# A change to a kernel

A Trainium2 kernel in raw Bass. Each change is traced through the code before it is run; then its result is given, and at the end why.

## The inputs

The reference program's inputs, by name, type and shape:

~~~text
x: float32 [6250, 256]
src: int32 [206250]
dst: int32 [206250]
L0_gnn_W: float32 [256, 256]
L0_gnn_att_src: float32 [8, 32]
L0_gnn_att_dst: float32 [8, 32]
L0_gnn_bias: float32 [256]
L0_gnn_ln_scale: float32 [256]
L0_gnn_ln_bias: float32 [256]
L0_ffn_router_w1: float32 [256, 128]
L0_ffn_router_b1: float32 [128]
L0_ffn_router_w2: float32 [128, 6]
L0_ffn_router_b2: float32 [6]
L0_ffn_expert_w1: float32 [6, 256, 256]
L0_ffn_expert_b1: float32 [6, 256]
L0_ffn_expert_w2: float32 [6, 256, 256]
L0_ffn_expert_b2: float32 [6, 256]
L0_ffn_expert_w3: float32 [6, 256, 256]
L0_ffn_expert_b3: float32 [6, 256]
~~~

## The kernel

This version passes the check below. Parts that the changes do not touch are left out, as marked.

~~~python
from contextlib import ExitStack
import concourse.bass as bass
from concourse import mybir
ALU = mybir.AluOpType
ACT = mybir.ActivationFunctionType
AX = mybir.AxisListType
F32 = mybir.dt.float32
BF16 = mybir.dt.bfloat16
I32 = mybir.dt.int32
U32 = mybir.dt.uint32
P = 128
N = 6250
NE = 206250
D = 256
H = 8
C = D // H
HC = C + 1
ROW = H * HC
NW = -(-N // P)
NPAD = NW * P
EPP = -(-NE // P)
IT = 4
IE = IT * P
GI = 4
GT = GI * IT
HG = GT // 2
NG_MIN = -(-(NE // IE + NW) // GI)
TRIPS = -(-(NG_MIN - 3) // 3)
NG = 3 * TRIPS + 3
NI = NG * GI
LE = NI * IE
NX = 6
RH = 128
BIG = 1e30
SLOPE = 0.2
EPS = 1e-5
TG = 7
NTG = NW // TG
TOK = TG * P
HT = TOK // 2
class Links:
    def __init__(self, engine, sem):
        self.engine, self.sem, self.n, self.trip, self.per_trip = engine, sem, 0, None, 0
    def mark(self, ins):
        ins.then_inc(self.sem, 1)
        self.n += 1
        return self.n if self.trip is None else self.trip * self.per_trip + self.n
    def need(self, mark):
        self.engine.wait_ge(self.sem, mark)
    def link(self, ins):
        self.need(self.mark(ins))
    def enter(self, trip, per_trip):
        self.n -= per_trip
        self.trip, self.per_trip, self.start = trip, per_trip, self.n
    def leave(self, trips):
        assert self.n - self.start == self.per_trip, (self.n - self.start, self.per_trip)
        self.n += self.per_trip * trips
        self.trip = None
def at_least(engine, sem, value):
    if not (isinstance(value, int) and value <= 0):
        engine.wait_ge(sem, value)
def turn(trip, k):
    return 3 * trip + k, trip + k // 3, k % 3
def build(nc, io):
    with ExitStack() as ctx:
        def sb(name, shape, dt=F32):
            return ctx.enter_context(nc.sbuf_tensor(name, shape, dt))
        def ps(name, shape):
            return ctx.enter_context(nc.psum_tensor(name, shape, F32))
        def sem(name):
            return ctx.enter_context(nc.semaphore(name))
        x_d, src_d, dst_d = io["x"], io["src"], io["dst"]
        out_d = io["out"]
        rows_d = nc.dram_tensor("rows_d", (NPAD, ROW), F32).ap()
        adst_d = nc.dram_tensor("adst_d", (NPAD, H), F32).ap()
        xn_d = nc.dram_tensor("xn_d", (NPAD, D), F32).ap()
        sums_d = nc.dram_tensor("sums_d", (NI * P, ROW), F32).ap()
        arena = sb("arena", [P, 3 * GT * ROW])
        X = arena[:, 0:NW * D].rearrange("p (t d) -> p t d", t=NW)
        G = arena[:, :].rearrange("p (b t c) -> p b t c", b=3, t=GT)
        slot = lambda i, k: GI * k + i
        S = sb("S", [P, 3, GT, P])
        S16 = sb("S16", [P, 3, GT, P], BF16)
        ST16 = sb("ST16", [P, GT, P], BF16)
        ident = sb("ident", [P, P])
        ident16 = sb("ident16", [P, P], BF16)
        ones = sb("ones", [P, P])
        lane = sb("lane", [P, P])
        lane16 = sb("lane16", [P, P], BF16)
        lane_p = sb("lane_p", [P, 1])
        item_end = sb("item_end", [P, GT])
        winb = sb("winb", [P, NI])
        reset = sb("reset", [P, NI])
        table = sb("table", [1, NI, 2], I32)
        sums_idx = sb("sums_idx", [P, NW], U32)
# ... lines 96 to 99 left out
        thr_p = sb("thr_p", [NW + 1, 1])
        below = sb("below", [P, NW + 1])
        rowno = sb("rowno", [NW + 1, 1])
        rowno_u = sb("rowno_u", [NW + 1, 1], U32)
        found = S[0:NW + 1, 0, :, :].rearrange("p t e -> p (t e)")[:, 0:EPP].bitcast(I32)
        less = S[0:NW + 1, 1, :, :].rearrange("p t e -> p (t e)")[:, 0:EPP]
        cnt = sb("cnt", [NW + 1, 1])
        wst = sb("wst", [NW + 1, 1])
        diffm = sb("diffm", [NW + 1, NW])
        before = sb("before", [NW, NW])
        tailc = sb("tailc", [NW, 1])
        nit_i = sb("nit_i", [NW, 2], I32)
        nit = sb("nit", [NW, 1])
        i0 = sb("i0", [NW, 1])
        i1 = sb("i1", [NW, 1])
        i1t = sb("i1t", [NW, 1])
        dcol = sb("dcol", [NW, 1])
        diagl = sb("diagl", [NW, NW])
        iota_i = sb("iota_i", [NW, NI])
        ge = sb("ge", [NW, NI])
        oneh = sb("oneh", [NW, NI])
        w128 = sb("w128", [NW, P])
# ... lines 122 to 126 left out
        stat = sb("stat", [P, TG, 6])
        mv = sb("mv", [P, 2, TG, 2])
        sd = sb("sd", [P, 2, TG])
        rs = sb("rs", [P, 2, TG])
# ... lines 131 to 135 left out
        xn_s = [o.rearrange("p (t d) -> p t d", t=TG)
                for o in (flat_S16[:, 0:TG * D], flat_S[:, 3 * GT * P - TG * D:3 * GT * P])]
# ... lines 138 to 140 left out
        spread = sb("spread", [GT, IT, GI * H])
        spread16 = sb("spread16", [GT, IT, GI * H], BF16)
        gap = sb("gap", [GI * H, 3, IE])
        F = sb("F", [GI * H, IE])
# ... lines 145 to 152 left out
        M = sb("M", [P, GI + 1, H])
# ... lines 154 to 156 left out
        R = sb("R", [P, 3, GI + 1, 2 * H])
# ... lines 158 to 161 left out
        df = sb("df", [P, GT, H])
        scaled = sb("scaled", [P, ROW])
        acc = sb("acc", [P, 3, GI, ROW])
        b0 = ps("b0", [P, 512])
        b1 = ps("b1", [P, 512])
        b2 = ps("b2", [P, 512])
        b3 = ps("b3", [P, 512])
        b4 = ps("b4", [P, 512])
        b5 = ps("b5", [P, 512])
        b6 = ps("b6", [P, 512])
        b7 = ps("b7", [P, 512])
# ... lines 173 to 182 left out
        s_apart = sem("s_apart")
        s_last = sem("s_last")
        s_w = sem("s_w")
        s_x = sem("s_x")
        s_v = sem("s_v")
        s_below = sem("s_below")
        s_rowcnt = sem("s_rowcnt")
        s_rowno = sem("s_rowno")
        s_row = sem("s_row")
        s_wst = sem("s_wst")
        s_wcnt = sem("s_wcnt")
        s_nit = sem("s_nit")
        s_i0 = sem("s_i0")
        s_diagl = sem("s_diagl")
        s_lists = sem("s_lists")
        s_items = sem("s_items")
# ... lines 199 to 236 left out
        def carve(space, at, *shape):
            n = 1
            for q in shape:
                n *= q
            names = " ".join("abcd"[:len(shape)])
            sizes = {"abcd"[i]: q for i, q in enumerate(shape[:-1])}
            return space[:, at:at + n].rearrange(f"p ({names}) -> p {names}", **sizes), at + n
# ... lines 244 to 258 left out
        EB = sb("EB", [P, 2, NX, 2])
        RB2 = sb("RB2", [P, NX])
        VEC = sb("VEC", [P, 3, D])
# ... lines 262 to 311 left out
        NLAY = 2 + NX * 8
        NCOMB = TG * (NX + 1)
        def apart(engine):
            engine.sem_inc(s_apart, 1)
        def rows_stored(engine):
            engine.wait_ge(s_hst[0], 48 * (NTG // 2 + 1))
            engine.wait_ge(s_hst[1], 48 * (NTG // 2))
        x_t = x_d.rearrange("(t p) d -> p t d", p=P)
        block = ctx.enter_context(nc.Block())
        @block.sync
        def _(sp):
            dst_pp = dst_d[0:P * EPP].rearrange("(p e) -> p e", p=P)
            with nc.allow_non_contiguous_dma(reason="one number per partition"):
                sp.dma_start(last_i[:, :], dst_pp[:, EPP - 1:EPP]).then_inc(s_last, 16)
            sp.dma_start(W_s[:, :, :], io["W"].rearrange("(c p) n -> p c n", p=P)).then_inc(s_w, 16)
            for n, a in enumerate((io["att_src"], io["att_dst"])):
                sp.dma_start(att[:, n, :], a.rearrange("h c -> (h c)").partition_broadcast(P)).then_inc(s_w, 16)
            for t in range(0, NW, 7):
                sp.dma_start(X[:, t:t + 7, :], x_t[:, t:t + 7, :]).then_inc(s_x, 16)
            for tile, dram in zip((EW1, EW2, EW3), (io["ew1"], io["ew2"], io["ew3"])):
                sp.dma_start(tile[:, :, :, :], dram.rearrange("e (c p) n -> p e c n", p=P)).then_inc(s_ew, 16)
            sp.dma_start(RW1[:, :, :], io["rw1"].rearrange("(c p) n -> p c n", p=P)).then_inc(s_ew, 16)
# ... lines 334 to 341 left out
            for n, dram in enumerate((io["bias"], io["ln_scale"], io["ln_bias"])):
                sp.dma_start(VEC[:, n, :], dram.partition_broadcast(P)).then_inc(s_ew, 16)
            def store_rows(g, b):
                sp.wait_ge(s_hrow, TG * (g + 1))
                tiles = lambda dram: dram[bass.ds(g * TOK, TOK), :].rearrange("(t p) c -> p t c", p=P)
                sp.dma_start(tiles(rows_d), hrow[b][:, :, 0:ROW]).then_inc(s_hst[b], 16)
                sp.dma_start(tiles(adst_d), hrow[b][:, :, ROW:ROW + H]).then_inc(s_hst[b], 16)
                sp.dma_start(tiles(xn_d), xn_s[b][:, :, :]).then_inc(s_hst[b], 16)
            for g in range(3):
                store_rows(g, g % 2)
            with sp.Fori(1, NTG // 2) as trip:
                for k in (1, 2):
                    store_rows(2 * trip + k, k % 2)
            rows_stored(sp)
            sp.wait_ge(s_items, 1)
            def load_edges(j, q, b):
                at_least(sp, s_cast, j - 2)
                for i in range(GI):
                    start = sp.value_load(table[0:1, bass.ds(GI * j + i, 1), 0], min_val=0, max_val=LE - IE)
                    sp.dma_start(erow[IT * i:IT * i + IT, b, 0:P],
                                 src_d[bass.ds(start, IE)].rearrange("(k e) -> k e", k=IT)).then_inc(s_eld[b], 16)
                    d = dst_d[bass.ds(start, IE + 2)]
                    sp.dma_start(erow[IT * i:IT * i + IT, b, P:2 * P + 2],
                                 bass.AP(d.tensor, d.offset, [[P, IT], [1, P + 2]])).then_inc(s_eld[b], 16)
            def load_nodes(j, q, b):
                at_least(sp, s_ex, j - 2)
                for i in range(GI):
                    node = sp.value_load(table[0:1, bass.ds(GI * j + i, 1), 1], min_val=0, max_val=NPAD - P)
                    sp.dma_start(R[:, b, 1 + i, 0:H], adst_d[bass.ds(node, P), :]).then_inc(s_nld[b], 16)
            for k in range(6):
                load_edges(*turn(0, k))
                if k:
                    load_nodes(*turn(0, k - 1))
            with sp.Fori(2, NG // 3) as trip:
                for k in range(3):
                    load_edges(*turn(trip, k))
# ... lines 378 to 380 left out
            def load_node_group(g):
                at_least(sp, s_tp4, 4 * g)
                nodes = bass.ds(g * TOK, TOK)
                for n, dram in enumerate((x_d, xn_d)):
                    sp.dma_start(XL[:, n, :, :], dram[nodes, :].rearrange("(t p) d -> p t d", p=P)).then_inc(s_xl, 16)
            def store_nodes(g, b):
                sp.wait_ge(s_comb, NCOMB * (g + 1))
                sp.dma_start(out_d[bass.ds(g * TOK, TOK), :].rearrange("(t p) d -> p t d", p=P),
                             X1[:, b, :, :]).then_inc(s_out[b], 16)
# ... lines 390 to 393 left out
            with sp.Fori(1, (NTG - 1) // 2) as trip:
                for b in range(2):
                    load_node_group(2 * trip + b + 1)
                    store_nodes(2 * trip + b, b)
            sp.wait_ge(s_comb, NCOMB * NTG)
            first, full = (NTG - 1) * TOK, N // P - (NTG - 1) * TG
            sp.dma_start(out_d[first:first + full * P, :].rearrange("(t p) d -> p t d", p=P),
# ... lines 401 to 405 left out
        def _(pool):
            iota = lambda o, pat, m: pool.iota(o, pattern=pat, base=0, channel_multiplier=m,
                                               allow_small_or_imprecise_dtypes=True)
            pool.memset(ident[:, :], 0.0).then_inc(s_ld, 1)
            pool.memset(diffm[:, :], 0.0).then_inc(s_ld, 1)
            pool.memset(before[:, :], 1.0).then_inc(s_ld, 1)
            pool.memset(tailc[:, :], 0.0).then_inc(s_ld, 1)
            pool.memset(item_end[:, :], 0.0).then_inc(s_ld, 1)
            pool.memset(spread[:, :, :], -BIG).then_inc(s_ld, 1)
            pool.memset(ones[:, :], 1.0).then_inc(s_const, 1)
            pool.memset(eps[:, :], EPS).then_inc(s_const, 1)
            iota(thr[:, :], [[P, NW + 1]], 0).then_inc(s_const, 1)
            iota(thr_p[:, :], [[0, 1]], P).then_inc(s_const, 1)
            iota(lane[:, :], [[1, P]], 0).then_inc(s_const, 1)
            iota(lane_p[:, :], [[0, 1]], 1).then_inc(s_const, 1)
            iota(iota_i[:, :], [[1, NI]], 0).then_inc(s_const, 1)
            iota(w128[:, :], [[0, P]], P).then_inc(s_const, 1)
            iota(expert[:, :, :], [[0, TG], [1, NX]], 0).then_inc(s_const, 1)
            pool.memset(prob[:, :, :], -1.0).then_inc(s_const, 1)
            def select(m, pat, base, mult, op, fill):
                return pool.affine_select(out=m, in_=m, compare_op=op, fill=fill, base=base,
                                          pattern=pat, channel_multiplier=mult)
            pool.wait_ge(s_ld, 6)
            select(ident[:, :], [[-1, P]], 0, 1, ALU.not_equal, 1.0).then_inc(s_const, 1)
            select(before[:, :], [[1, NW]], 0, -1, ALU.is_gt, 0.0).then_inc(s_const, 1)
            select(tailc[:, :], [[0, 1]], -(NW - 1), 1, ALU.not_equal, 1e6).then_inc(s_const, 1)
            select(spread[:, :, :].rearrange("p k (i h) -> p k i h", i=GI), [[-1, IT], [-IT, GI], [0, H]], 0, 1,
                   ALU.is_equal, 0.0).then_inc(s_const, 1)
            e = item_end[:, :].rearrange("p (i k) -> p i k", k=IT)
            select(e, [[0, GI], [1, IT]], -(IT - 1 + P - 1), 1, ALU.not_equal, 1.0).then_inc(s_const, 1)
            select(diffm[:, :], [[-1, NW]], 0, 1, ALU.not_equal, -1.0).then_inc(s_ld, 1)
            pool.wait_ge(s_ld, 7)
            select(diffm[:, :], [[-1, NW]], -1, 1, ALU.not_equal, 1.0).then_inc(s_const, 1)
            pool.wait_ge(s_rowno, 1)
            dst_pp = dst_d[0:P * EPP].rearrange("(p e) -> p e", p=P)
            pool.indirect_dma_start(found, None, dst_pp,
                                    bass.IndirectOffsetOnAxis(ap=rowno_u[:, 0:1], axis=0)).then_inc(s_row, 16)
            rows_stored(pool)
            def gather(j, q, b):
                pool.wait_ge(s_gidx, j + 1)
                for t in range(GT):
                    if t % IT == 0:
                        at_least(pool, s_pm, GI * (j - 3) + t // IT + 1)
                        apart(pool)
                    pool.indirect_dma_start(G[:, b, slot(t // IT, t % IT), :], None, rows_d,
                                            bass.IndirectOffsetOnAxis(ap=gidx[:, b, t:t + 1], axis=0)
                                            ).then_inc(s_gath[b], 16)
            for k in range(3):
                gather(*turn(0, k))
            with pool.Fori(1, NG // 3) as trip:
                for k in range(3):
                    gather(*turn(trip, k))
            for b in range(3):
                pool.wait_ge(s_sums[b], 16 * (NG // 3))
            for g in range(NTG):
                at_least(pool, s_smfree, g)
                for t in range(TG):
                    pool.indirect_dma_start(SM[:, t, :], None, sums_d,
                                            bass.IndirectOffsetOnAxis(ap=sums_idx[:, TG * g + t:TG * g + t + 1],
                                                                      axis=0)).then_inc(s_sm, 16)
        @block.vector
        def _(dve):
# ... lines 468 to 470 left out
            v.link(dve.tensor_copy(last[:, :], last_i[:, :]))
            dve.tensor_scalar(below[:, :], thr[:, :], last[:, 0:1], None, ALU.is_gt).then_inc(s_below, 1)
            dve.wait_ge(s_rowcnt, 1)
            v.link(dve.tensor_scalar(rowno[:, :], b0[0:NW + 1, 0:1], float(P - 1), None, ALU.min))
            dve.tensor_copy(rowno_u[:, :], rowno[:, :]).then_inc(s_rowno, 1)
            dve.wait_ge(s_row, 16)
            v.link(dve.tensor_scalar(less, found, thr_p[:, 0:1], None, ALU.is_lt))
            v.link(dve.tensor_reduce(cnt[:, :], less, AX.X, ALU.add))
            v.link(dve.scalar_tensor_tensor(out=wst[:, :], in0=rowno[:, :], scalar=float(EPP), in1=cnt[:, :],
                                            op0=ALU.mult, op1=ALU.add))
            dve.tensor_scalar(wst[:, :], wst[:, :], -1.0, None, ALU.add).then_inc(s_wst, 1)
            dve.wait_ge(s_wcnt, 1)
            v.link(dve.tensor_scalar(nit_i[:, 0:1], b1[0:NW, 0:1], float(IE - 1), None, ALU.add))
            v.link(dve.tensor_scalar(nit_i[:, 1:2], nit_i[:, 0:1], IE.bit_length() - 1, None,
                                     ALU.arith_shift_right))
            dve.tensor_scalar(nit[:, :], nit_i[:, 1:2], 1.0, None, ALU.max).then_inc(s_nit, 1)
            dve.wait_ge(s_i0, 1)
            v.link(dve.tensor_copy(i0[:, :], b2[0:NW, 0:1]))
            v.link(dve.tensor_tensor(i1t[:, :], i0[:, :], nit[:, :], ALU.add))
            v.link(dve.tensor_tensor(i1[:, :], i1t[:, :], tailc[:, :], ALU.add))
            v.link(dve.tensor_scalar(ge[:, :], iota_i[:, :], i0[:, 0:1], None, ALU.is_ge))
            v.link(dve.scalar_tensor_tensor(out=oneh[:, :], in0=iota_i[:, :], scalar=i1[:, 0:1], in1=ge[:, :],
                                            op0=ALU.is_lt, op1=ALU.mult))
            v.link(dve.scalar_tensor_tensor(out=dcol[:, :], in0=i0[:, :], scalar=-float(IE), in1=wst[0:NW, :],
                                            op0=ALU.mult, op1=ALU.add))
            v.link(dve.tensor_scalar(i1t[:, :], i1[:, :], float(NI), -1.0, ALU.min, ALU.add))
            dve.tensor_scalar(diagl[:, :], ident[0:NW, 0:NW], i1t[:, 0:1], None, ALU.mult).then_inc(s_diagl, 1)
            dve.wait_ge(s_lists, 1)
            v.link(dve.tensor_copy(winb[:, :], b3[:, 0:NI]))
            dve.tensor_copy(table[0:1, :, 1], winb[0:1, :])
            dve.scalar_tensor_tensor(out=table[0:1, :, 0], in0=iota_i[0:1, :], scalar=float(IE),
                                     in1=b4[0:1, 0:NI], op0=ALU.mult, op1=ALU.add).then_inc(s_items, 1)
            v.link(dve.memset(reset[:, 0:1], -BIG))
            v.link(dve.tensor_tensor(reset[:, 1:NI], winb[:, 1:NI], winb[:, 0:NI - 1], ALU.not_equal))
            v.link(dve.tensor_scalar(reset[:, 1:NI], reset[:, 1:NI], -BIG, None, ALU.mult))
            v.link(dve.tensor_scalar(sums_idx[:, :], b5[:, 0:NW], float(P), lane_p[:, 0:1], ALU.mult, ALU.add))
            dve.wait_ge(s_w, 48)
            for c in range(2):
                for n in range(2):
# ... lines 510 to 513 left out
                v.link(dve.tensor_copy(heads[:, :, 0:C], W_s[:, c, :].rearrange("p (h c) -> p h c", h=H)))
                v.link(dve.tensor_copy(heads[:, :, C], wa[:, c, 0, :]))
                dve.tensor_copy(Wcat[:, c, ROW:ROW + H], wa[:, c, 1, :]).then_inc(s_wcat, 1)
            dve.wait_ge(s_x, 16 * NTG)
            def node_group(g, b, used):
                xg = X[:, bass.ds(g * TG, TG), :]
                for t in range(TG):
                    one = dve.bn_stats(stat[:, t, :], xg[:, t, :])
                v.link(one)
                apart(dve)
                for t in range(TG):
                    one = dve.bn_aggr(mv[:, b, t, :], stat[:, t, :])
                one.then_inc(s_var, 1)
                dve.wait_ge(s_sd, g + 1)
                v.link(dve.reciprocal(rs[:, b, :], sd[:, b, :]))
                at_least(dve, s_hst[b], 48 * used)
                for t in range(TG + 1):
                    if t < TG:
                        dve.tensor_scalar(xn_s[b][:, t, :], xg[:, t, :], mv[:, b, t, 0:1], rs[:, b, t:t + 1],
                                          ALU.subtract, ALU.mult).then_inc(s_xn, 1)
                    if t:
                        n = TG * g + t - 1
                        dve.wait_ge(s_xtp, n + 1)
                        at_least(dve, s_hp, n - 1)
                        odd = (b + t - 1) % 2
                        dve.tensor_copy(xnT[:, odd, :, :], (b0, b3)[odd][:, 0:D].rearrange("p (c e) -> p c e", c=2)
                                        ).then_inc(s_xt, 1)
            for g in range(3):
                node_group(g, g % 2, g // 2)
            with dve.Fori(1, NTG // 2) as trip:
                v.enter(trip, 4)
                for k in (1, 2):
                    node_group(2 * trip + k, k % 2, trip + k // 2)
                v.leave(NTG // 2 - 1)
            rows_stored(dve)
            dve.tensor_copy(ident16[:, :], ident[:, :])
            dve.tensor_copy(spread16[:, :, :], spread[:, :, :])
            v.link(dve.tensor_copy(lane16[:, :], lane[:, :]))
            v.link(dve.memset(acc[:, 2, GI - 1, :], 0.0))
            v.link(dve.memset(M[:, GI, :], -BIG))
            v.link(dve.memset(R[:, 2, GI, H:2 * H], 0.0))
            def prepare(j, q, b):
                dve.wait_ge(s_cast, j + 1)
                dve.tensor_tensor(opens[:, :], erowf[:, P:2 * P + 1], erowf[:, P + 1:2 * P + 2],
                                  ALU.not_equal).then_inc(s_rend, 1)
            def place(j, q, b):
                dve.wait_ge(s_idxp, j + 1)
                dve.tensor_copy(gidx[:, b, :], idx_ps[:, 0, :]).then_inc(s_gidx, 1)
                items = bass.ds(GI * j, GI)
                dve.tensor_tensor(dloc[:, b, :].rearrange("p (i k) -> p i k", k=IT),
                                         idx_ps[:, 1, :].rearrange("p (i k) -> p i k", k=IT),
                                         winb[:, items].unsqueeze(2).to_broadcast([P, GI, IT]), ALU.subtract)
            def place_ends(j, q, b):
                dve.wait_ge(s_idxp, j + 1)
                dve.tensor_tensor(isend[:, b, :], end_ps, item_end[:, :], ALU.max).then_inc(s_prep, 1)
            def one_hot(j, q, b):
                dve.wait_ge(s_prep, j + 1)
                at_least(dve, s_pm, GI * (j - 2))
                dve.tensor_tensor(S16[:, b, :, :], dloc[:, b, :].unsqueeze(2).to_broadcast([P, GT, P]),
                                  lane16[:, :].unsqueeze(1).to_broadcast([P, GT, P]), ALU.is_equal).then_inc(s_S, 1)
            def scan(j, q, b):
                dve.wait_ge(s_gap, j + 1)
                dve.wait_ge(s_sT, j + 1)
                dve.tensor_tensor_scan(F[:, :], gap[:, b, :], b0[0:GI * H, :], -BIG, ALU.add, ALU.max).then_inc(s_scan, 1)
            def ends(j, q, b, between):
                part = lambda n: Fe16[:, :, n * H:(n + 1) * H]
# ... lines 580 to 631 left out
            def logits(j, q, b, between=lambda n: None):
# ... lines 633 to 643 left out
                v.need(one)
                dve.tensor_scalar(df[:, :, :], df[:, :, :], 0.0, None, ALU.min).then_inc(s_df, 1)
            def message(j, q, b, i):
                dve.wait_ge(s_wt, j + 1)
                g = G[:, b, i:GT:GI, :].rearrange("p t (h c) -> p t h c", h=H)
                dve.tensor_tensor(g[:, :, :, 0:C], g[:, :, :, 0:C], g[:, :, :, C:HC].to_broadcast([P, IT, H, C]),
                                  ALU.mult).then_inc(s_msg, 1)
            def rescale(j, q, b, i):
                dve.wait_ge(s_alpha, j + 1)
                if i == 0:
                    at_least(dve, s_sums[b], 16 * q)
                at_least(dve, s_acc, GI * j + i)
                old = acc[:, (b + 2) % 3, GI - 1, :] if i == 0 else acc[:, b, i - 1, :]
                return v.mark(dve.tensor_tensor(scaled[:, :].rearrange("p (h c) -> p h c", h=H),
                                                old.rearrange("p (h c) -> p h c", h=H),
                                                alpha[:, b, i, :].unsqueeze(2).to_broadcast([P, H, HC]), ALU.mult))
            def add(j, q, b, i, one):
                v.need(one)
                dve.wait_ge(s_pm, GI * j + i + 1)
                dve.tensor_tensor(acc[:, b, i, :], scaled[:, :], sum_bank(i), ALU.add).then_inc(s_acc, 1)
            def accumulate(j, q, b, i):
                add(j, q, b, i, rescale(j, q, b, i))
            for k in range(2):
                prepare(*turn(0, k))
                place(*turn(0, k))
                place_ends(*turn(0, k))
            one_hot(*turn(0, 0))
            def body(trip, k, back=True, prep=True, ahead=True):
                now, ago, following = turn(trip, k), turn(trip, k - 1), turn(trip, k + 1)
                ends(*now, lambda: prep and prepare(*turn(trip, k + 2)))
                if ahead:
                    one_hot(*following)
                def places(n):
                    if prep and n < 2:
                        (place, place_ends)[n](*turn(trip, k + 2))
                if back:
                    logits(*ago, places)
                    message(*ago, 0)
                else:
                    places(0)
                    places(1)
                if back:
                    for i in range(1, GI):
                        message(*ago, i)
                marks = {}
                def old_sums(n):
                    if n == 2 * GI - 1:
                        if ahead:
                            scan(*following)
                    elif back and n == 2 * GI:
                        add(*ago, GI - 1, marks[GI - 1])
                    elif back and n % 2 == 0:
                        marks[n // 2] = rescale(*ago, n // 2)
                    elif back:
                        add(*ago, n // 2, marks[n // 2])
                shifts(*now, old_sums)
# ... lines 700 to 738 left out
            def elu(g, b):
                dve.wait_ge(s_exp, g + 1)
                v.link(dve.scalar_tensor_tensor(out=flat(X1[:, b, :, :]), in0=flat(XL[:, 1, :, :]), scalar=-1.0,
                                                in1=flat(X1[:, b, :, :]), op0=ALU.add, op1=ALU.max))
                statistics(b).then_inc(s_var4, 1)
# ... lines 744 to 750 left out
            def first_norm(g, b):
                v.link(normalize(X1[:, b, :, :], g, b, 2 * g + 1))
                v.link(dve.tensor_tensor(X1[:, b, :, :], X1[:, b, :, :], over_tiles(1), ALU.mult))
                v.link(dve.tensor_tensor(X1[:, b, :, :], X1[:, b, :, :], over_tiles(2), ALU.add))
                v.link(dve.tensor_tensor(X1[:, b, :, :], X1[:, b, :, :], XL[:, 0, :, :], ALU.add))
                statistics(b).then_inc(s_var4, 1)
            def second_norm(g, b):
                normalize(XL[:, 1, :, :], g, b, 2 * g + 2).then_inc(s_xn4, 1)
# ... lines 759 to 826 left out
        def _(act):
            def node_group(g, b, used):
                act.wait_ge(s_var, g + 1)
                nc.scalar.activation(sd[:, b, :], mv[:, b, :, 1], ACT.Sqrt, bias=eps[:, 0:1]).then_inc(s_sd, 1)
                at_least(act, s_hst[b], 48 * used)
                for t in range(TG):
                    act.wait_ge(s_hp, TG * g + t + 1)
                    nc.scalar.copy(hrow[b][:, t, :], (b1, b2)[(b + t) % 2][:, 0:ROW + H]).then_inc(s_hrow, 1)
            act.wait_ge(s_const, 16)
            for g in range(3):
                node_group(g, g % 2, g // 2)
            with act.Fori(1, NTG // 2) as trip:
                for k in (1, 2):
                    node_group(2 * trip + k, k % 2, trip + k // 2)
            rows_stored(act)
            def casts(j, q, b):
                act.wait_ge(s_eld[b], 2 * GI * 16 * (q + 1))
                at_least(act, s_idxp, j)
                nc.scalar.copy(erowf[:, :], erow[:, b, :]).then_inc(s_cast, 1)
            def gaps(j, q, b):
                act.wait_ge(s_idxp, j + 1)
                nc.scalar.copy(gap[:, b, :], gap_ps).then_inc(s_gap, 1)
            def st_copies(j, q, b):
                at_least(act, s_ex, j)
                for half in range(2):
                    act.wait_ge(s_stp, 2 * j + half + 1)
                    nc.scalar.copy(ST16[:, HG * half:HG * (half + 1), :].rearrange("p t e -> p (t e)"),
                                   st_ps[half]).then_inc(s_st, 1)
            def one_hot_32(j, q, b):
                act.wait_ge(s_S, j + 1)
                at_least(act, s_pm, GI * (j - 2))
                nc.scalar.copy(S[:, b, :, :], S16[:, b, :, :]).then_inc(s_S32, 1)
            def alphas(j, q, b):
                act.wait_ge(s_da, j + 1)
                nc.scalar.activation(alpha[:, b, :, :], da[:, :, :], ACT.Exp).then_inc(s_alpha, 1)
            def weights(j, q, b):
                act.wait_ge(s_df, j + 1)
                w = G[:, b, :, :].rearrange("p t (h c) -> p (t h) c", h=H)[:, :, C]
                nc.scalar.activation(w, df[:, :, :].rearrange("p t h -> p (t h)"), ACT.Exp).then_inc(s_wt, 1)
            def store_sums(j, q, b):
                act.wait_ge(s_acc, GI * (j + 1))
                act.dma_start(sums_d[bass.ds(GI * P * j, GI * P), :].rearrange("(i p) c -> p i c", p=P),
                              acc[:, b, :, :]).then_inc(s_sums[b], 16)
            for k in range(2):
                casts(*turn(0, k))
                gaps(*turn(0, k))
            def body(trip, k, back=2, prep=True):
                if prep:
                    casts(*turn(trip, k + 2))
                if back:
                    weights(*turn(trip, k - 1))
                if prep:
                    gaps(*turn(trip, k + 2))
                st_copies(*turn(trip, k))
                one_hot_32(*turn(trip, k))
                if back == 2:
                    store_sums(*turn(trip, k - 2))
                alphas(*turn(trip, k))
# ... lines 885 to 894 left out
            act.sem_inc(s_bank, 4)
            act.wait_ge(s_ew, 16 * 23)
            def negative_exp(g):
                act.wait_ge(s_neg, g + 1)
                nc.scalar.activation(XL[:, 1, :, :], XL[:, 1, :, :], ACT.Exp).then_inc(s_exp, 1)
            def deviation(done):
                act.wait_ge(s_var4, done)
                nc.scalar.activation(st_d[:, :], st_m[:, :, 1], ACT.Sqrt, bias=eps[:, 0:1]).then_inc(s_sd4, 1)
            def transposed(g, b):
# ... lines 904 to 909 left out
            def layer(g, b, n, out, bias):
                act.wait_ge(s_lay, NLAY * g + n + 1)
                nc.scalar.activation(out, lay_bank(b, n), ACT.Relu, bias=bias).then_inc(s_bank, 1)
# ... lines 913 to 919 left out
            def hidden(g, b, e, lay):
                out = (h1T, h2T)[lay]
                for m in range(2):
                    for hf in range(2):
                        layer(g, b, 2 + 8 * e + 4 * lay + 2 * m + hf, out[:, m, hf * HT:(hf + 1) * HT],
                              EB[:, lay, e, m:m + 1])
            def node_body(g, b, ahead=True):
                router(g, b)
                for e in range(NX):
# ... lines 929 to 947 left out
        def _(pe):
            pe.wait_ge(s_const, 16)
            pe.wait_ge(s_below, 1)
            pe.matmul(b0[0:NW + 1, 0:1], below[:, :], ones[:, 0:1], start=True, stop=True).then_inc(s_rowcnt, 1)
            pe.wait_ge(s_wst, 1)
            pe.matmul(b1[0:NW, 0:1], diffm[:, :], wst[:, :], start=True, stop=True).then_inc(s_wcnt, 1)
            pe.wait_ge(s_nit, 1)
            pe.matmul(b2[0:NW, 0:1], before[:, :], nit[:, :], start=True, stop=True).then_inc(s_i0, 1)
            pe.wait_ge(s_diagl, 1)
            pe.matmul(b3[:, 0:NI], w128[:, :], oneh[:, :], start=True, stop=True)
            pe.matmul(b4[0:1, 0:NI], dcol[:, :], oneh[:, :], start=True, stop=True)
            pe.matmul(b5[:, 0:NW], ones[0:NW, :], diagl[:, :], start=True, stop=True).then_inc(s_lists, 1)
            def node_group(g, b):
                for t in range(TG + 1):
                    if t < TG:
                        n, odd = TG * g + t, (b + t) % 2
                        pe.wait_ge(s_xn, n + 1)
                        at_least(pe, s_xt, n - 1)
                        for c in range(2):
                            one = pe.transpose((b0, b3)[odd][:, c * P:(c + 1) * P],
                                               xn_s[b][:, t, c * P:(c + 1) * P], ident[:, :])
                        one.then_inc(s_xtp, 1)
                    if t:
                        n, odd = TG * g + t - 1, (b + t - 1) % 2
                        pe.wait_ge(s_xt, n + 1)
                        at_least(pe, s_hrow, n - 1)
                        for c in range(2):
                            one = pe.matmul((b1, b2)[odd][:, 0:ROW + H], xnT[:, odd, c, :], Wcat[:, c, :],
                                            start=(c == 0), stop=(c == 1))
                        one.then_inc(s_hp, 1)
            pe.wait_ge(s_wcat, 2)
            for g in range(3):
                node_group(g, g % 2)
            with pe.Fori(1, NTG // 2) as trip:
                for k in (1, 2):
                    node_group(2 * trip + k, k % 2)
            pe.wait_ge(s_hrow, NW)
            def prepare(j, q, b):
                pe.wait_ge(s_cast, j + 1)
                at_least(pe, s_prep, j)
                pe.wait_ge(s_rend, j + 1)
                at_least(pe, s_gap, j)
                apart(pe)
                for k in range(IT):
                    pe.matmul(gap_ps[:, k * P:(k + 1) * P], spread16[:, k, :], opens[:, 0:P],
                              start=True, stop=True)
                for n, o in ((0, erowf[:, 0:P]), (1, erowf[:, P + 1:2 * P + 1])):
                    pe.transpose(idx_ps[:, n, :], o, ident[0:GT, 0:GT])
                pe.transpose(end_ps, opens[:, 1:P + 1], ident16[0:GT, 0:GT]).then_inc(s_idxp, 1)
            def transpose_one_hot(j, q, b):
                pe.wait_ge(s_S, j + 1)
# ... lines 999 to 1049 left out
            def body(trip, k, back=True, prep=True, ahead=True):
                now, ago = turn(trip, k), turn(trip, k - 1)
                maxima_back(*now)
                if back:
                    expand(*ago)
                node_maxima(*now)
                if prep:
                    prepare(*turn(trip, k + 2))
                transpose_one_hot(*now)
                if back:
                    for i in range(GI - 1):
                        sum_item(*ago, i)
                if ahead:
                    a_src_rows(*turn(trip, k + 1))
                if back:
                    sum_item(*ago, GI - 1)
# ... lines 1066 to 1087 left out
            def layer(g, b, n, weights, x, hf):
                pe.wait_ge(s_bank, NLAY * g + n + 1)
                for c in range(2):
                    one = pe.matmul(lay_bank(b, n), weights(c), x[:, c, hf * HT:(hf + 1) * HT],
                                    start=(c == 0), stop=(c == 1))
                one.then_inc(s_lay, 1)
# ... lines 1094 to 1109 left out
            def to_add(g, b, n, pairs):
                at_least(pe, s_comb, NCOMB * g + max(n - 1, 0))
                for k, (l, r) in enumerate(pairs):
                    one = pe.matmul(eo_bank(b, n), l, r, start=(k == 0), stop=(k == len(pairs) - 1))
                one.then_inc(s_eo, 1)
# ... lines 1115 to 1122 left out
            def expert_out(g, b, e):
                pe.wait_ge(s_bank, NLAY * g + 2 + 8 * (e + 1) + 4)
                for t in range(TG):
                    to_add(g, b, TG * (e + 1) + t,
                           [(h2T[:, c, t * P:(t + 1) * P], EW3[:, e, c, :]) for c in range(2)])
# ... lines 1128 to 1146 left out
_IN = {'W': 'L0_gnn_W', 'att_src': 'L0_gnn_att_src', 'att_dst': 'L0_gnn_att_dst', 'bias': 'L0_gnn_bias',
# ... lines 1148 to 1151 left out
def kernel(**inputs):
# ... lines 1153 to 1166 left out
    io = {name: nc.dram_tensor(f"in_{name}", a.shape, mybir.dt.from_np(a.dtype), kind="ExternalInput").ap()
          for name, a in given.items()}
    io['out'] = nc.dram_tensor("out_x", (N, D), F32, kind="ExternalOutput").ap()
# ... lines 1170 to 1173 left out
~~~

## The check

Each version is built for the chip and then run in the instruction-level simulator with its race detector on. The run must end, and the outputs must be finite and agree with the reference within bounds. A version can fail by a data race, a semaphore race, a deadlock, NaN or inf, wrong values, a read of memory that it has not written, or a refusal by the build. The simulator fills memory that was never written with NaN and refuses most reads of bytes that still belong to an earlier tile. The race detector takes semaphore waits and drains, with what follows from them, as order. Queue order serves between TensorE's matmuls and transposes, except in the row-tile case below; on another engine it does not order a compute instruction's write after an earlier compute instruction's read, whatever the distance. It also counts as data races, when nothing orders them, two engines on one PSUM bank and 32-partition quadrant, reads included; two matmuls from different row tiles of one tiling mode into one bank and quadrant; and two Pool instructions in which different Q7 cores both read or both write the same 16 partitions, the cores being counted from each operand's start partition. A wait on an engine's compute instruction covers its earlier compute instructions. Most reads of SBUF or PSUM bytes last written under another tensor's name are refused, padding included.

## Change 1, to the kernel above

~~~diff
--- before.py
+++ after.py
@@ -101,8 +101,6 @@
         below = sb("below", [P, NW + 1])
         rowno = sb("rowno", [NW + 1, 1])
         rowno_u = sb("rowno_u", [NW + 1, 1], U32)
-        found = S[0:NW + 1, 0, :, :].rearrange("p t e -> p (t e)")[:, 0:EPP].bitcast(I32)
-        less = S[0:NW + 1, 1, :, :].rearrange("p t e -> p (t e)")[:, 0:EPP]
         cnt = sb("cnt", [NW + 1, 1])
         wst = sb("wst", [NW + 1, 1])
         diffm = sb("diffm", [NW + 1, NW])
@@ -162,6 +160,8 @@
         df = sb("df", [P, GT, H])
         scaled = sb("scaled", [P, ROW])
         acc = sb("acc", [P, 3, GI, ROW])
+        less = acc[0:NW + 1, :, :, :].rearrange("p b i c -> p (b i c)")[:, 0:EPP]
+        found = less.bitcast(I32)
         b0 = ps("b0", [P, 512])
         b1 = ps("b1", [P, 512])
         b2 = ps("b2", [P, 512])
@@ -183,7 +183,7 @@
         s_apart = sem("s_apart")
         s_last = sem("s_last")
         s_w = sem("s_w")
-        s_x = sem("s_x")
+        s_x = [sem(f"s_x{g}") for g in range(4)]
         s_v = sem("s_v")
         s_below = sem("s_below")
         s_rowcnt = sem("s_rowcnt")
@@ -326,8 +326,8 @@
             sp.dma_start(W_s[:, :, :], io["W"].rearrange("(c p) n -> p c n", p=P)).then_inc(s_w, 16)
             for n, a in enumerate((io["att_src"], io["att_dst"])):
                 sp.dma_start(att[:, n, :], a.rearrange("h c -> (h c)").partition_broadcast(P)).then_inc(s_w, 16)
-            for t in range(0, NW, 7):
-                sp.dma_start(X[:, t:t + 7, :], x_t[:, t:t + 7, :]).then_inc(s_x, 16)
+            for g in range(NTG):
+                sp.dma_start(X[:, TG * g:TG * (g + 1), :], x_t[:, TG * g:TG * (g + 1), :]).then_inc(s_x[min(g, 3)], 16)
             for tile, dram in zip((EW1, EW2, EW3), (io["ew1"], io["ew2"], io["ew3"])):
                 sp.dma_start(tile[:, :, :, :], dram.rearrange("e (c p) n -> p e c n", p=P)).then_inc(s_ew, 16)
             sp.dma_start(RW1[:, :, :], io["rw1"].rearrange("(c p) n -> p c n", p=P)).then_inc(s_ew, 16)
@@ -347,12 +347,12 @@
                 sp.dma_start(tiles(rows_d), hrow[b][:, :, 0:ROW]).then_inc(s_hst[b], 16)
                 sp.dma_start(tiles(adst_d), hrow[b][:, :, ROW:ROW + H]).then_inc(s_hst[b], 16)
                 sp.dma_start(tiles(xn_d), xn_s[b][:, :, :]).then_inc(s_hst[b], 16)
-            for g in range(3):
-                store_rows(g, g % 2)
+            for g in range(2):
+                store_rows(g, g)
             with sp.Fori(1, NTG // 2) as trip:
-                for k in (1, 2):
-                    store_rows(2 * trip + k, k % 2)
-            rows_stored(sp)
+                for b in range(2):
+                    store_rows(2 * trip + b, b)
+            store_rows(NTG - 1, 0)
             sp.wait_ge(s_items, 1)
             def load_edges(j, q, b):
                 at_least(sp, s_cast, j - 2)
@@ -368,10 +368,13 @@
                 for i in range(GI):
                     node = sp.value_load(table[0:1, bass.ds(GI * j + i, 1), 1], min_val=0, max_val=NPAD - P)
                     sp.dma_start(R[:, b, 1 + i, 0:H], adst_d[bass.ds(node, P), :]).then_inc(s_nld[b], 16)
-            for k in range(6):
+            load_edges(*turn(0, 0))
+            load_edges(*turn(0, 1))
+            rows_stored(sp)
+            load_nodes(*turn(0, 0))
+            for k in range(2, 6):
                 load_edges(*turn(0, k))
-                if k:
-                    load_nodes(*turn(0, k - 1))
+                load_nodes(*turn(0, k - 1))
             with sp.Fori(2, NG // 3) as trip:
                 for k in range(3):
                     load_edges(*turn(trip, k))
@@ -471,39 +474,8 @@
             v.link(dve.tensor_copy(last[:, :], last_i[:, :]))
             dve.tensor_scalar(below[:, :], thr[:, :], last[:, 0:1], None, ALU.is_gt).then_inc(s_below, 1)
             dve.wait_ge(s_rowcnt, 1)
-            v.link(dve.tensor_scalar(rowno[:, :], b0[0:NW + 1, 0:1], float(P - 1), None, ALU.min))
+            v.link(dve.tensor_scalar(rowno[:, :], b4[0:NW + 1, 0:1], float(P - 1), None, ALU.min))
             dve.tensor_copy(rowno_u[:, :], rowno[:, :]).then_inc(s_rowno, 1)
-            dve.wait_ge(s_row, 16)
-            v.link(dve.tensor_scalar(less, found, thr_p[:, 0:1], None, ALU.is_lt))
-            v.link(dve.tensor_reduce(cnt[:, :], less, AX.X, ALU.add))
-            v.link(dve.scalar_tensor_tensor(out=wst[:, :], in0=rowno[:, :], scalar=float(EPP), in1=cnt[:, :],
-                                            op0=ALU.mult, op1=ALU.add))
-            dve.tensor_scalar(wst[:, :], wst[:, :], -1.0, None, ALU.add).then_inc(s_wst, 1)
-            dve.wait_ge(s_wcnt, 1)
-            v.link(dve.tensor_scalar(nit_i[:, 0:1], b1[0:NW, 0:1], float(IE - 1), None, ALU.add))
-            v.link(dve.tensor_scalar(nit_i[:, 1:2], nit_i[:, 0:1], IE.bit_length() - 1, None,
-                                     ALU.arith_shift_right))
-            dve.tensor_scalar(nit[:, :], nit_i[:, 1:2], 1.0, None, ALU.max).then_inc(s_nit, 1)
-            dve.wait_ge(s_i0, 1)
-            v.link(dve.tensor_copy(i0[:, :], b2[0:NW, 0:1]))
-            v.link(dve.tensor_tensor(i1t[:, :], i0[:, :], nit[:, :], ALU.add))
-            v.link(dve.tensor_tensor(i1[:, :], i1t[:, :], tailc[:, :], ALU.add))
-            v.link(dve.tensor_scalar(ge[:, :], iota_i[:, :], i0[:, 0:1], None, ALU.is_ge))
-            v.link(dve.scalar_tensor_tensor(out=oneh[:, :], in0=iota_i[:, :], scalar=i1[:, 0:1], in1=ge[:, :],
-                                            op0=ALU.is_lt, op1=ALU.mult))
-            v.link(dve.scalar_tensor_tensor(out=dcol[:, :], in0=i0[:, :], scalar=-float(IE), in1=wst[0:NW, :],
-                                            op0=ALU.mult, op1=ALU.add))
-            v.link(dve.tensor_scalar(i1t[:, :], i1[:, :], float(NI), -1.0, ALU.min, ALU.add))
-            dve.tensor_scalar(diagl[:, :], ident[0:NW, 0:NW], i1t[:, 0:1], None, ALU.mult).then_inc(s_diagl, 1)
-            dve.wait_ge(s_lists, 1)
-            v.link(dve.tensor_copy(winb[:, :], b3[:, 0:NI]))
-            dve.tensor_copy(table[0:1, :, 1], winb[0:1, :])
-            dve.scalar_tensor_tensor(out=table[0:1, :, 0], in0=iota_i[0:1, :], scalar=float(IE),
-                                     in1=b4[0:1, 0:NI], op0=ALU.mult, op1=ALU.add).then_inc(s_items, 1)
-            v.link(dve.memset(reset[:, 0:1], -BIG))
-            v.link(dve.tensor_tensor(reset[:, 1:NI], winb[:, 1:NI], winb[:, 0:NI - 1], ALU.not_equal))
-            v.link(dve.tensor_scalar(reset[:, 1:NI], reset[:, 1:NI], -BIG, None, ALU.mult))
-            v.link(dve.tensor_scalar(sums_idx[:, :], b5[:, 0:NW], float(P), lane_p[:, 0:1], ALU.mult, ALU.add))
             dve.wait_ge(s_w, 48)
             for c in range(2):
                 for n in range(2):
@@ -514,22 +486,22 @@
                 v.link(dve.tensor_copy(heads[:, :, 0:C], W_s[:, c, :].rearrange("p (h c) -> p h c", h=H)))
                 v.link(dve.tensor_copy(heads[:, :, C], wa[:, c, 0, :]))
                 dve.tensor_copy(Wcat[:, c, ROW:ROW + H], wa[:, c, 1, :]).then_inc(s_wcat, 1)
-            dve.wait_ge(s_x, 16 * NTG)
-            def node_group(g, b, used):
-                xg = X[:, bass.ds(g * TG, TG), :]
-                for t in range(TG):
-                    one = dve.bn_stats(stat[:, t, :], xg[:, t, :])
+            def statistics_of(g, t):
+                return dve.bn_stats(stat[:, t, :], X[:, bass.ds(g * TG + t, 1), :].rearrange("p a d -> p (a d)"))
+            def moments(b, one):
                 v.link(one)
                 apart(dve)
                 for t in range(TG):
                     one = dve.bn_aggr(mv[:, b, t, :], stat[:, t, :])
                 one.then_inc(s_var, 1)
+            def node_group(g, b, used, x_loaded):
                 dve.wait_ge(s_sd, g + 1)
                 v.link(dve.reciprocal(rs[:, b, :], sd[:, b, :]))
                 at_least(dve, s_hst[b], 48 * used)
                 for t in range(TG + 1):
                     if t < TG:
-                        dve.tensor_scalar(xn_s[b][:, t, :], xg[:, t, :], mv[:, b, t, 0:1], rs[:, b, t:t + 1],
+                        x_t_ = X[:, bass.ds(g * TG + t, 1), :].rearrange("p a d -> p (a d)")
+                        dve.tensor_scalar(xn_s[b][:, t, :], x_t_, mv[:, b, t, 0:1], rs[:, b, t:t + 1],
                                           ALU.subtract, ALU.mult).then_inc(s_xn, 1)
                     if t:
                         n = TG * g + t - 1
@@ -538,20 +510,54 @@
                         odd = (b + t - 1) % 2
                         dve.tensor_copy(xnT[:, odd, :, :], (b0, b3)[odd][:, 0:D].rearrange("p (c e) -> p c e", c=2)
                                         ).then_inc(s_xt, 1)
-            for g in range(3):
-                node_group(g, g % 2, g // 2)
+                    if t < TG and x_loaded:
+                        dve.wait_ge(*x_loaded)
+                        one = statistics_of(g + 1, t)
+                if x_loaded:
+                    moments(1 - b, one)
+            dve.wait_ge(s_x[0], 16)
+            for t in range(TG):
+                one = statistics_of(0, t)
+            moments(0, one)
+            for g in range(2):
+                node_group(g, g, 0, (s_x[g + 1], 16))
+            dve.wait_ge(s_row, 16)
+            v.link(dve.tensor_scalar(less, found, thr_p[:, 0:1], None, ALU.is_lt))
+            v.link(dve.tensor_reduce(cnt[:, :], less, AX.X, ALU.add))
+            v.link(dve.scalar_tensor_tensor(out=wst[:, :], in0=rowno[:, :], scalar=float(EPP), in1=cnt[:, :],
+                                            op0=ALU.mult, op1=ALU.add))
+            dve.tensor_scalar(wst[:, :], wst[:, :], -1.0, None, ALU.add).then_inc(s_wst, 1)
             with dve.Fori(1, NTG // 2) as trip:
-                v.enter(trip, 4)
-                for k in (1, 2):
-                    node_group(2 * trip + k, k % 2, trip + k // 2)
+                v.enter(trip, 2 * 2)
+                for b in range(2):
+                    node_group(2 * trip + b, b, trip, (s_x[3], 16 * (NTG - 3)))
                 v.leave(NTG // 2 - 1)
-            rows_stored(dve)
-            dve.tensor_copy(ident16[:, :], ident[:, :])
-            dve.tensor_copy(spread16[:, :, :], spread[:, :, :])
-            v.link(dve.tensor_copy(lane16[:, :], lane[:, :]))
-            v.link(dve.memset(acc[:, 2, GI - 1, :], 0.0))
-            v.link(dve.memset(M[:, GI, :], -BIG))
-            v.link(dve.memset(R[:, 2, GI, H:2 * H], 0.0))
+            dve.wait_ge(s_wcnt, 1)
+            v.link(dve.tensor_scalar(nit_i[:, 0:1], b5[0:NW, 0:1], float(IE - 1), None, ALU.add))
+            v.link(dve.tensor_scalar(nit_i[:, 1:2], nit_i[:, 0:1], IE.bit_length() - 1, None,
+                                     ALU.arith_shift_right))
+            dve.tensor_scalar(nit[:, :], nit_i[:, 1:2], 1.0, None, ALU.max).then_inc(s_nit, 1)
+            dve.wait_ge(s_i0, 1)
+            v.link(dve.tensor_copy(i0[:, :], b6[0:NW, 0:1]))
+            v.link(dve.tensor_tensor(i1t[:, :], i0[:, :], nit[:, :], ALU.add))
+            v.link(dve.tensor_tensor(i1[:, :], i1t[:, :], tailc[:, :], ALU.add))
+            v.link(dve.tensor_scalar(ge[:, :], iota_i[:, :], i0[:, 0:1], None, ALU.is_ge))
+            v.link(dve.scalar_tensor_tensor(out=oneh[:, :], in0=iota_i[:, :], scalar=i1[:, 0:1], in1=ge[:, :],
+                                            op0=ALU.is_lt, op1=ALU.mult))
+            v.link(dve.scalar_tensor_tensor(out=dcol[:, :], in0=i0[:, :], scalar=-float(IE), in1=wst[0:NW, :],
+                                            op0=ALU.mult, op1=ALU.add))
+            v.link(dve.tensor_scalar(i1t[:, :], i1[:, :], float(NI), -1.0, ALU.min, ALU.add))
+            dve.tensor_scalar(diagl[:, :], ident[0:NW, 0:NW], i1t[:, 0:1], None, ALU.mult).then_inc(s_diagl, 1)
+            node_group(NTG - 1, 0, NTG // 2, None)
+            dve.wait_ge(s_lists, 1)
+            v.link(dve.tensor_copy(winb[:, :], b4[:, 0:NI]))
+            dve.tensor_copy(table[0:1, :, 1], winb[0:1, :])
+            dve.scalar_tensor_tensor(out=table[0:1, :, 0], in0=iota_i[0:1, :], scalar=float(IE),
+                                     in1=b5[0:1, 0:NI], op0=ALU.mult, op1=ALU.add).then_inc(s_items, 1)
+            v.link(dve.memset(reset[:, 0:1], -BIG))
+            v.link(dve.tensor_tensor(reset[:, 1:NI], winb[:, 1:NI], winb[:, 0:NI - 1], ALU.not_equal))
+            v.link(dve.tensor_scalar(reset[:, 1:NI], reset[:, 1:NI], -BIG, None, ALU.mult))
+            v.link(dve.tensor_scalar(sums_idx[:, :], b7[:, 0:NW], float(P), lane_p[:, 0:1], ALU.mult, ALU.add))
             def prepare(j, q, b):
                 dve.wait_ge(s_cast, j + 1)
                 dve.tensor_tensor(opens[:, :], erowf[:, P:2 * P + 1], erowf[:, P + 1:2 * P + 2],
@@ -667,6 +673,13 @@
                 prepare(*turn(0, k))
                 place(*turn(0, k))
                 place_ends(*turn(0, k))
+            rows_stored(dve)
+            dve.tensor_copy(ident16[:, :], ident[:, :])
+            dve.tensor_copy(spread16[:, :, :], spread[:, :, :])
+            v.link(dve.tensor_copy(lane16[:, :], lane[:, :]))
+            v.link(dve.memset(acc[:, 2, GI - 1, :], 0.0))
+            v.link(dve.memset(M[:, GI, :], -BIG))
+            v.link(dve.memset(R[:, 2, GI, H:2 * H], 0.0))
             one_hot(*turn(0, 0))
             def body(trip, k, back=True, prep=True, ahead=True):
                 now, ago, following = turn(trip, k), turn(trip, k - 1), turn(trip, k + 1)
@@ -833,12 +846,12 @@
                     act.wait_ge(s_hp, TG * g + t + 1)
                     nc.scalar.copy(hrow[b][:, t, :], (b1, b2)[(b + t) % 2][:, 0:ROW + H]).then_inc(s_hrow, 1)
             act.wait_ge(s_const, 16)
-            for g in range(3):
-                node_group(g, g % 2, g // 2)
+            for g in range(2):
+                node_group(g, g, 0)
             with act.Fori(1, NTG // 2) as trip:
-                for k in (1, 2):
-                    node_group(2 * trip + k, k % 2, trip + k // 2)
-            rows_stored(act)
+                for b in range(2):
+                    node_group(2 * trip + b, b, trip)
+            node_group(NTG - 1, 0, NTG // 2)
             def casts(j, q, b):
                 act.wait_ge(s_eld[b], 2 * GI * 16 * (q + 1))
                 at_least(act, s_idxp, j)
@@ -870,6 +883,7 @@
             for k in range(2):
                 casts(*turn(0, k))
                 gaps(*turn(0, k))
+            rows_stored(act)
             def body(trip, k, back=2, prep=True):
                 if prep:
                     casts(*turn(trip, k + 2))
@@ -948,15 +962,7 @@
         def _(pe):
             pe.wait_ge(s_const, 16)
             pe.wait_ge(s_below, 1)
-            pe.matmul(b0[0:NW + 1, 0:1], below[:, :], ones[:, 0:1], start=True, stop=True).then_inc(s_rowcnt, 1)
-            pe.wait_ge(s_wst, 1)
-            pe.matmul(b1[0:NW, 0:1], diffm[:, :], wst[:, :], start=True, stop=True).then_inc(s_wcnt, 1)
-            pe.wait_ge(s_nit, 1)
-            pe.matmul(b2[0:NW, 0:1], before[:, :], nit[:, :], start=True, stop=True).then_inc(s_i0, 1)
-            pe.wait_ge(s_diagl, 1)
-            pe.matmul(b3[:, 0:NI], w128[:, :], oneh[:, :], start=True, stop=True)
-            pe.matmul(b4[0:1, 0:NI], dcol[:, :], oneh[:, :], start=True, stop=True)
-            pe.matmul(b5[:, 0:NW], ones[0:NW, :], diagl[:, :], start=True, stop=True).then_inc(s_lists, 1)
+            pe.matmul(b4[0:NW + 1, 0:1], below[:, :], ones[:, 0:1], start=True, stop=True).then_inc(s_rowcnt, 1)
             def node_group(g, b):
                 for t in range(TG + 1):
                     if t < TG:
@@ -976,11 +982,20 @@
                                             start=(c == 0), stop=(c == 1))
                         one.then_inc(s_hp, 1)
             pe.wait_ge(s_wcat, 2)
-            for g in range(3):
-                node_group(g, g % 2)
+            for g in range(2):
+                node_group(g, g)
             with pe.Fori(1, NTG // 2) as trip:
-                for k in (1, 2):
-                    node_group(2 * trip + k, k % 2)
+                for b in range(2):
+                    node_group(2 * trip + b, b)
+            pe.wait_ge(s_wst, 1)
+            pe.matmul(b5[0:NW, 0:1], diffm[:, :], wst[:, :], start=True, stop=True).then_inc(s_wcnt, 1)
+            pe.wait_ge(s_nit, 1)
+            pe.matmul(b6[0:NW, 0:1], before[:, :], nit[:, :], start=True, stop=True).then_inc(s_i0, 1)
+            node_group(NTG - 1, 0)
+            pe.wait_ge(s_diagl, 1)
+            pe.matmul(b4[:, 0:NI], w128[:, :], oneh[:, :], start=True, stop=True)
+            pe.matmul(b5[0:1, 0:NI], dcol[:, :], oneh[:, :], start=True, stop=True)
+            pe.matmul(b7[:, 0:NW], ones[0:NW, :], diagl[:, :], start=True, stop=True).then_inc(s_lists, 1)
             pe.wait_ge(s_hrow, NW)
             def prepare(j, q, b):
                 pe.wait_ge(s_cast, j + 1)
~~~

### Trace

1. Hunks in order.
   - `found` and `less` leave `S` and become one view of `acc[0:50]`, columns 0..1611 of 3168, with `found` its I32 bitcast.
   - `s_x` becomes four semaphores: groups 0, 1 and 2 get one each, and groups 3..6 share `s_x[3]`.
   - SP stores rows as 2 + 2x2 + 1 groups. `rows_stored(sp)` moves behind `load_edges` 0 and 1.
   - DVE: the window search is spread among the node groups, and its banks become b4, b5, b6, b4/b5/b7. `bn_stats` of group g+1 runs inside group g.
   - DVE: `rows_stored(dve)`, the `ident16`, `spread16` and `lane16` copies and three memsets move behind the first two prepare/place/place_ends.
   - ACT has the same loop split, with `rows_stored(act)` behind casts/gaps 0 and 1.
   - PE has the search matmuls spread out on the new banks, and node group 6 separate.

2. Constants: NW=49, NTG=7, EPP=1612, NI=456, GT=16. Is the `acc` view large enough? 3·4·264 = 3168 ≥ 1612, so yes. Pool's indirect DMA writes `found` after `s_rowno`, and DVE reads it after `dve.wait_ge(s_row, 16)`. The compare is elementwise in place on identical 4-byte addresses, and `v.link` orders the reduce after it. The later `acc` writers are on DVE behind those links, and the memset of `acc[:, 2, 3, :]` covers columns 2904 and up. Nothing remains open here.

3. `s_x` counts. Node group 0 statistics wait `s_x[0]` at 16. `node_group(0, …)` waits `s_x[1]` and `node_group(1, …)` waits `s_x[2]`, each with a single DMA behind it. Groups 2..5 wait `s_x[3]` ≥ 16·(7−3) = 64, and four DMAs give exactly 64, so no partial sum can meet the wait.

4. Can `statistics_of(g + 1, t)` overwrite `stat` before the `bn_aggr` of group g has read it? DVE queue order does not settle a write after a read. The last `bn_aggr` increments `s_var`, ACT waits it and increments `s_sd`, and `dve.wait_ge(s_sd, g + 1)` precedes the new `bn_stats`. That chain orders them.

5. `moments(1 - b, one)` overwrites `mv[:, 1-b]`. The earlier readers are group g−1's `tensor_scalar` and ACT's Sqrt. DVE waited `s_xtp` for every tile of group g−1, which PE raises after `s_xn`, and it waited `s_sd` ≥ g. ACT overwrites `sd[:, 1-b]` only after `s_var`, which follows the linked reciprocal of group g−1. Both are ordered.

6. The `v` count in the loop: each `node_group` links a reciprocal and one `moments`, so a trip has 2·2 = 4 and `v.enter(trip, 2 * 2)` agrees. Trip 1 returns 4 + (n0 − 4) + i = n0 + i. Trips 1 and 2 run groups 2, 3, 4, 5; `leave(2)` leaves n0 + 8. Group 6's moments come from group 5, and its tail passes `None`. `used` is 0, 0, 1, 1, 2, 2, 3, so group 6 waits `s_hst[0]` ≥ 144, which is the stores of groups 0, 2 and 4.

7. Does the interleaving deadlock? DVE raises `s_wst` after group 1. PE takes it after group 5, writes b5 and raises `s_wcnt`; DVE answers `s_nit`, PE writes b6 and raises `s_i0`, DVE raises `s_diagl`, both do group 6, and PE then waits `s_diagl` and raises `s_lists`. Each wait is met by an instruction earlier on the other queue.

8. PSUM banks. b4 is read by DVE for `rowno` and rewritten by PE after `s_diagl`, which covers that read. b5 is read for `nit_i` before `s_nit`, then rewritten after `s_diagl`. b7 is read for `sums_idx` after `s_items`; could PE's edge phase write there first? Its first `prepare` waits `s_rend` ≥ 1, which DVE raises after `sums_idx`, so that order also holds. Which banks `gap_ps` and `idx_ps` occupy is in left-out lines.

9. SP now issues `load_edges` 0 and 1 before `rows_stored(sp)`. They need `table`, guarded by `sp.wait_ge(s_items, 1)`, and read only the `src` and `dst` inputs. `load_nodes`, which reads `adst_d`, follows `rows_stored(sp)`. The gathers of `rows_d` follow `rows_stored(pool)`. The definition of `erow` is left out.

10. The moved DVE copies: who reads `ident16`, `spread16` and `lane16` before their new place? DVE's order is now
    - `for k in range(2): prepare(...); place(...); place_ends(...)`,
    - then `rows_stored(dve)`,
    - then `dve.tensor_copy(ident16[:, :], ident[:, :])` and `dve.tensor_copy(spread16[:, :, :], spread[:, :, :])`.

    `lane16` is read first in `one_hot(*turn(0, 0))`, which stands after its linked copy. The other two need PE's side.

11. PE's `prepare(0, 0, 0)`: `pe.wait_ge(s_cast, 1)` is met by ACT's first cast. `at_least(pe, s_prep, 0)` vanishes. `pe.wait_ge(s_rend, 1)` is met by DVE's `opens` write in `prepare`, and `at_least(pe, s_gap, 0)` vanishes. Then four matmuls run with `spread16[:, k, :]` as the stationary operand, and the last transpose uses `ident16[0:GT, 0:GT]` as identity before raising `s_idxp` to 1.

12. Could the copies run before those reads anyway? DVE, after `prepare`, executes `place`, whose first line is `dve.wait_ge(s_idxp, j + 1)`, here ≥ 1. Only PE's final transpose of `prepare(0)` raises `s_idxp`. `place(1)` likewise waits for 2. So the DVE sequencer reaches the copies only after PE has read both tensors twice. It is not a matter of timing: the waits force the reads first.

13. Is there another writer? `spread16` and `ident16` are tensors of their own from `sb(...)`. Pool writes `spread` and `ident`, the F32 versions, and no printed line other than the moved copies writes the bf16 pair. In the version before, the copies preceded the `prepare` calls, and `s_rend` covered them because it was a later DVE instruction. That cover is lost. PE reads spread16's 4·32 bf16 columns on 16 partitions without any write having reached them.

14. What results? The bytes hold the simulator's NaN fill. If the read itself is not stopped, `gap_ps` turns NaN at once and `gap` follows through ACT. The order of read and later write is fixed through `s_idxp`, so it is not a race, and no wait is left unmet.

15. The remaining moves: memsets of `acc`, `M` and `R` stand before `one_hot` and `body`. ACT's `rows_stored` precedes `st_copies` and `one_hot_32`, and DVE's precedes `one_hot`, so `S` and `S16` are not overwritten while the row stores still read `xn_s`. No further fault shows on the printed lines.

16. Weighing: the node-phase pipelining, counts and banks hold. One fault is certain on every schedule: PE's first `prepare` reads `spread16` and `ident16` before DVE writes them. The forecast is a read of never-written memory at that first matmul, with NaN on the way as the other name the same event might take.

Verdict before the run: it reads memory that it has not written, or goes out of bounds (chance of passing: 3 in 100).

### Result

The version read memory that it had not written, or went out of bounds.

~~~text
RuntimeError: Attempt to read data for sbuf tensor spread16 (id: 59) accessed memory that's uninitialized
~~~

## Trying a fix

Step 13 found it: `spread16` in the message is the stationary operand of the first `gap_ps` matmul, and `ident16` in the same `prepare` shares the slip. Both copies must precede DVE's first `prepare`, whose `s_rend` increment then covers them; `lane16` is first read later.

~~~diff
--- before.py
+++ after.py
@@ -670,4 +670,6 @@
             def accumulate(j, q, b, i):
                 add(j, q, b, i, rescale(j, q, b, i))
+            dve.tensor_copy(ident16[:, :], ident[:, :])
+            dve.tensor_copy(spread16[:, :, :], spread[:, :, :])
             for k in range(2):
                 prepare(*turn(0, k))
@@ -675,6 +677,4 @@
                 place_ends(*turn(0, k))
             rows_stored(dve)
-            dve.tensor_copy(ident16[:, :], ident[:, :])
-            dve.tensor_copy(spread16[:, :, :], spread[:, :, :])
             v.link(dve.tensor_copy(lane16[:, :], lane[:, :]))
             v.link(dve.memset(acc[:, 2, GI - 1, :], 0.0))
~~~

PE's wait for `s_rend` at 1 now follows both copies, and their sources are complete because DVE's `s_rowcnt` wait follows PE's `s_const` wait at 16. The tensors are separate allocations, so the unfinished row stores do not touch them, and no `v` count moves. The remaining risk is a second fault behind the first: left-out storage of `erow`, `erowf` or `opens` may likely matter, since they are written before the stores are known complete. Chance of passing: 83 in 100.

The patched version passed the check.

The run confirms the patched version under this check; it was not run on a chip. The patch cures the fault and adds no wait: `rows_stored(dve)` stays behind the two rounds, so the early preparation is kept. The cause's "must precede" is too strong: the copies could also stand between DVE's first `prepare` and the `place` after it, with a semaphore raised after them that PE awaits before its first `gap_ps` matmul. Where change 1 put them, such a wait would deadlock, since `place` waits for the `s_idxp` that PE raises only after its reads. The doubt over `erow`, `erowf` and `opens` rested on left-out lines, and the run raised no fault there.

## Why change 1 failed

The deciding rule comes from the check: a version can fail by a read of memory that it has not written, and a matmul's read of a never-written stationary operand is refused. Ahead of the change the copies stood before `prepare`, so PE's wait on a later DVE instruction covered them, as a wait on an engine's compute instruction covers its earlier compute instructions.

The fault is not only the simulator's: on a chip, by the code's waits, the first two `gap_ps` and `end_ps` are computed from whatever those bytes hold (not run).

The trace in hindsight. The cause reached is the real one. Steps 10 to 13 decided it, and they hold; step 16 forecast both the kind of failure and the matmul where it showed.

Recounted: 1612 of 3168 columns, 64 for `s_x[3]`, four marks a trip, 144 on `s_hst[0]`, 4·32 bf16 columns on 16 partitions.

Steps 8 and 9 left `gap_ps`, `idx_ps` and `erow` open as unprinted. The patched version keeps the pipelining, the banks and the early `load_edges`, and it passed, so the check found no fault in them.

To carry over. When initialising copies are moved behind a handshake with another engine, check whether that engine's half of the handshake already reads them; a wait that used to cover them as earlier instructions stops doing so.
